# A change to a kernel

A Trainium2 kernel in Tile for eight cores. Each change is traced through the code before it is run; then its result is given, and at the end why.

## The inputs

From the reference program:

~~~python
kernel_name = 'mk_cond_seq_d1_seqx_r4_e9ce3f'
~~~

The reference program's inputs, by name, type and shape, before any split over the cores:

~~~text
x: bfloat16 [2, 1024, 288]
cond_1152: bfloat16 [2, 288]
L0_cond_w_adaln: bfloat16 [288, 1728]
L0_cond_b_adaln: bfloat16 [1728]
L0_cond_w_qkv: bfloat16 [288, 864]
L0_cond_b_qkv: bfloat16 [864]
L0_cond_w_proj: bfloat16 [288, 288]
L0_cond_b_proj: bfloat16 [288]
L0_cond_w_gate: bfloat16 [288, 4]
L0_cond_w1: bfloat16 [4, 288, 1152]
L0_cond_b1: bfloat16 [4, 1152]
L0_cond_w2: bfloat16 [4, 1152, 288]
L0_cond_b2: bfloat16 [4, 288]
~~~

## The kernel

This version passes the check below.

~~~python
from concourse import bass, mybir
F32 = mybir.dt.float32
F16 = mybir.dt.float16
BF16 = mybir.dt.bfloat16
I32 = mybir.dt.int32
U32 = mybir.dt.uint32
ACT = mybir.ActivationFunctionType
OP = mybir.AluOpType
ENG = mybir.EngineType
C = 288
KT = 3
KR = 96
NH = 16
HD = 18
NE = 4
HID = 1152
HT = 9
SHIFT = 40.0
LMIN = 1e-25
LMAX = 1e30
SM = HD ** -0.5
GRP = ((0, 6), (6, 6), (12, 4))
GOF = {h: (g, h - h0) for g, (h0, n) in enumerate(GRP) for h in range(h0, h0 + n)}
def input_shard_spec():
    return {"x": ("core_a", ("core_b", "hbm"), None), "cond_1152": ("core_a", None)}
def kernel(tc, ins, outs):
    nc = tc.nc
    out = outs[0]
    x, cond = ins["x"], ins["cond_1152"]
    w_ad, b_ad = ins["L0_cond_w_adaln"], ins["L0_cond_b_adaln"]
    w_qkv, b_qkv = ins["L0_cond_w_qkv"], ins["L0_cond_b_qkv"]
    w_pr, b_pr = ins["L0_cond_w_proj"], ins["L0_cond_b_proj"]
    w_gt = ins["L0_cond_w_gate"]
    w1, b1 = ins["L0_cond_w1"], ins["L0_cond_b1"]
    w2, b2 = ins["L0_cond_w2"], ins["L0_cond_b2"]
    def row(ap1d):
        return ap1d.rearrange("(o n) -> o n", o=1)
    def kr(t):
        return 97 if t == 0 else 96
    with (
        tc.sbuf_pool(name="cst", bufs=1) as cst,
        tc.sbuf_pool(name="wk", bufs=2) as wk,
        tc.sbuf_pool(name="pp", bufs=9) as pp,
        tc.psum_pool(name="ps", bufs=2) as ps,
        tc.manual_schedule(engines={ENG.PE, ENG.Activation, ENG.DVE, ENG.Pool, ENG.SP}),
    ):
        def work(name="w"):
            return ps.tile([128, 512], F32, name=name, tag="w", bufs=2)
        xs = cst.tile([128, 2, C], BF16, name="xs")
        nc.sync.dma_start(out=xs[:], in_=x.rearrange("o (p i) c -> p (o i) c", p=128))
        ccol = cst.tile([96, KT], BF16, name="ccol")
        nc.scalar.dma_start(out=ccol[:], in_=cond.rearrange("o (t k) -> k (o t)", k=96))
        wad = cst.tile([97, KT, 6 * C], BF16, name="wad")
        wadv = w_ad.rearrange("(t k) n -> k t n", k=KR)
        nc.sync.dma_start(out=wad[0:96, :, 0 : 2 * C], in_=wadv[:, :, 0 : 2 * C])
        nc.sync.dma_start(out=wad[96:97, 0, :], in_=row(b_ad))
        wq = cst.tile([97, KT, 3 * C], BF16, name="wq")
        nc.sync.dma_start(out=wq[0:96], in_=w_qkv.rearrange("(t k) n -> k t n", k=KR))
        nc.sync.dma_start(out=wq[96:97, 0, :], in_=row(b_qkv))
        nc.sync.dma_start(out=wad[0:96, :, 2 * C : 6 * C], in_=wadv[:, :, 2 * C : 6 * C])
        wp = cst.tile([97, KT, C], BF16, name="wp")
        nc.sync.dma_start(out=wp[0:96], in_=w_pr.rearrange("(t k) n -> k t n", k=KR))
        nc.sync.dma_start(out=wp[96:97, 0, :], in_=row(b_pr))
        wg = cst.tile([96, KT, NE], BF16, name="wg")
        nc.sync.dma_start(out=wg[:], in_=w_gt.rearrange("(t k) n -> k t n", k=KR))
        b2s = cst.tile([1, NE, C], BF16, name="b2s")
        nc.sync.dma_start(out=b2s[:], in_=b2.rearrange("(o e) n -> o e n", o=1))
        w1s = cst.tile([97, NE, KT, HID], BF16, name="w1s")
        w2s = [cst.tile([128, HT, C], BF16, name=f"w2_{e}") for e in range(NE)]
        warm = cst.tile([1, 1], F32, name="warm")
        nc.vector.memset(warm[:], 0.0)
        nc.scalar.activation(out=warm[:], in_=warm[:], func=ACT.Exp)
        pid = nc.vector.partition_id()
        nshift = cst.tile([128, 1], F32, name="nshift")
        nc.vector.memset(nshift[:], -SHIFT)
        ident = cst.tile([128, 128], F16, name="ident")
        nc.gpsimd.memset(ident[:], 1.0)
        nc.gpsimd.affine_select(
            out=ident[:], in_=ident[:], compare_op=OP.is_equal, fill=0.0, base=0,
            pattern=[[-1, 128]], channel_multiplier=1,
        )
        mask = cst.tile([128, 6], F16, name="mask")
        nc.gpsimd.memset(mask[:], 1.0)
        nc.gpsimd.affine_select(
            out=mask[:], in_=mask[:], compare_op=OP.is_ge, fill=0.0, base=0,
            pattern=[[-HD, 6]], channel_multiplier=1,
        )
        nc.gpsimd.affine_select(
            out=mask[:], in_=mask[:], compare_op=OP.is_ge, fill=0.0, base=HD - 1,
            pattern=[[HD, 6]], channel_multiplier=-1,
        )
        ones1 = cst.tile([1, 128], BF16, name="ones1")
        nc.vector.memset(ones1[:], 1.0)
        scol = cst.tile([97, KT, 128], F16, name="scol")
        nc.vector.memset(scol[96:97, 0, :], 1.0)
        hT = cst.tile([97, KT, 256], F16, name="hT")
        nc.vector.memset(hT[96:97, 0, :], 1.0)
        xnT = [cst.tile([97, KT, 128], F16, name=f"xnT{i}") for i in range(2)]
        aT = [cst.tile([97, KT, 128], F16, name=f"aT{i}") for i in range(2)]
        v_sb = [cst.tile([128, 2, NH, HD + 1], F16, name=f"v{j}") for j in range(4)]
        kT = [cst.tile([128, 3, 256], F16, name=f"kT{j}") for j in range(4)]
        vsend = cst.tile([128, 2, C], F16, name="vsend")
        allk = cst.tile([108, 8, 768], F16, name="allk")
        allv = cst.tile([128, 8, 2 * C], F16, name="allv")
        iota4 = cst.tile([128, NE], F32, name="iota4")
        onec = cst.tile([128, 1], F16, name="onec")
        nc.vector.memset(onec[:], 1.0)
        zz = cst.tile([128, NH * (HD + 1)], F16, name="zz")
        nc.vector.memset(zz[:], 0.0)
        def late_consts():
            for j in range(1, 4):
                nc.gpsimd.memset(kT[j][96:128], 0.0)
            for j in range(4):
                nc.gpsimd.memset(v_sb[j][:, :, :, HD : HD + 1], 1.0)
            for i in range(2):
                nc.gpsimd.memset(xnT[i][96:97, 0, :], 1.0)
                nc.gpsimd.memset(aT[i][96:97, 0, :], 1.0)
            for e in range(NE):
                nc.gpsimd.memset(iota4[:, e : e + 1], float(e))
        def late_weights():
            sink = cst.tile([1, 16], F16, name="sink")
            nc.sync.dma_start(out=sink[:], in_=allv[0:1, 0, 0:16])
            for e in range(NE):
                nc.sync.dma_start(out=w2s[e][:], in_=w2[e].rearrange("(p j) n -> p j n", p=128))
            for e in range(NE):
                nc.sync.dma_start(out=w1s[0:96, e], in_=w1[e].rearrange("(t k) n -> k t n", k=KR))
                nc.sync.dma_start(out=w1s[96:97, e, 0, :], in_=b1[e : e + 1, :])
        modc = cst.tile([96, 4, KT], F32, name="modc")
        scc = cst.tile([97, KT], F16, name="scc")
        nc.vector.memset(scc[96:97], 1.0)
        def silu():
            sth = wk.tile([96, KT], F32, name="sth")
            nc.scalar.activation(out=sth[:], in_=ccol[:], func=ACT.Tanh, scale=0.5)
            sth2 = wk.tile([96, KT], F32, name="sth2")
            nc.vector.tensor_scalar(out=sth2[:], in0=sth[:], scalar1=0.5, scalar2=0.5, op0=OP.mult, op1=OP.add)
            nc.vector.tensor_mul(out=scc[0:96], in0=sth2[:], in1=ccol[:])
        def mod_cols(parts, slot, name):
            pm = work(name)
            n = len(parts)
            for a, part in enumerate(parts):
                for ch in range(KT):
                    for t in range(KT):
                        c0 = part * C + ch * 96
                        nc.tensor.matmul(
                            pm[0:96, a * KT + ch : a * KT + ch + 1],
                            lhsT=wad[0 : kr(t), t, c0 : c0 + 96], rhs=scc[0 : kr(t), t : t + 1],
                            start=(t == 0), stop=(t == KT - 1),
                        )
            nc.vector.tensor_copy(out=modc[:, slot : slot + n], in_=pm[0:96, 0 : n * KT].rearrange("p (a t) -> p a t", a=n))
            nc.vector.tensor_scalar_add(out=modc[:, slot + 1], in0=modc[:, slot + 1], scalar1=1.0)
        half = cst.tile([128, 2], F32, name="half")
        nc.vector.memset(half[:], -0.5)
        euler = cst.tile([128, 1], F32, name="euler")
        nc.vector.memset(euler[:], 2.718281828459045)
        def rsqrt(y, v):
            nc.gpsimd.tensor_scalar(out=y, in0=v, scalar1=1e-6, scalar2=None, op0=OP.add)
            nc.gpsimd.tensor_tensor(out=y, in0=y, in1=half[:, 0 : y.shape[1]], op=OP.pow)
        def ln1():
            mvs = []
            for i in range(2):
                mv = wk.tile([128, 2], F32, name=f"mv{i}")
                st = wk.tile([128, 6], F32, name=f"st{i}", tag="st")
                nc.vector.bn_stats(out=st[:], in_=xs[:, i])
                nc.vector.bn_aggr(out=mv[:], in_=st[:])
                y = wk.tile([128, 1], F32, name=f"rs{i}")
                rsqrt(y[:], mv[:, 1:2])
                mvs.append((mv, y))
            silu()
            xh = [wk.tile([128, C], F16, name=f"xh{i}") for i in range(2)]
            for i in range(2):
                mv, y = mvs[i]
                nc.vector.tensor_scalar(out=xh[i][:], in0=xs[:, i], scalar1=mv[:, 0:1], scalar2=y[:], op0=OP.subtract, op1=OP.mult)
            mod_cols([0, 1], 0, "pm1")
            pt = [ps.tile([96, KT, 256], F16, name=f"pt{a}", tag="s", bufs=2) for a in range(2)]
            for i in range(2):
                for t in range(KT):
                    nc.tensor.transpose(pt[t // 2][:, t, i * 128 : (i + 1) * 128], xh[i][:, t * 96 : (t + 1) * 96], ident[:])
            for t in (2, 0, 1):
                o = hT[0:96, t]
                if t == 2:
                    nc.scalar.activation(out=o, in_=pt[1][:, t], func=ACT.Identity, scale=modc[:, 1, t : t + 1], bias=modc[:, 0, t : t + 1])
                else:
                    nc.vector.tensor_scalar(out=o, in0=pt[0][:, t], scalar1=modc[:, 1, t : t + 1], scalar2=modc[:, 0, t : t + 1], op0=OP.mult, op1=OP.add)
        qs = cst.tile([128, 3, 128], F16, name="qs")
        qbd = [cst.tile([128, NH, 128], F16, name=f"qbd{i}") for i in range(2)]
        def qk_mm(base, g, dst):
            c0 = base + GRP[g][0] * HD
            for t in range(KT):
                nc.tensor.matmul(dst, lhsT=wq[0 : kr(t), t, c0 : c0 + 128], rhs=hT[0 : kr(t), t], start=(t == 0), stop=(t == KT - 1))
        def q_group(g):
            n = GRP[g][1]
            pq = work(f"pq{g}")
            qk_mm(0, g, pq[:, 0:256])
            nc.vector.tensor_mul(
                out=qbd[0][:, GRP[g][0] : GRP[g][0] + n], in0=pq[:, 0:128].unsqueeze(1).broadcast_to([128, n, 128]),
                in1=mask[:, 0:n].unsqueeze(2).broadcast_to([128, n, 128]),
            )
            nc.vector.tensor_copy(out=qs[:, g], in_=pq[:, 128:256])
        def q_late(g):
            n = GRP[g][1]
            nc.vector.tensor_mul(
                out=qbd[1][:, GRP[g][0] : GRP[g][0] + n], in0=qs[:, g].unsqueeze(1).broadcast_to([128, n, 128]),
                in1=mask[:, 0:n].unsqueeze(2).broadcast_to([128, n, 128]),
            )
        pk12 = []
        def k_group(g):
            if g == 0:
                pk = work("pk0")
                qk_mm(C, 0, pk[:, 0:256])
                nc.scalar.copy(out=kT[0][:, 0], in_=pk[:, 0:256])
            elif g == 1:
                pk12.append(work("pk12"))
                qk_mm(C, 1, pk12[0][:, 0:256])
            else:
                qk_mm(C, 2, pk12[0][:, 256:512])
                nc.vector.tensor_copy(out=kT[0][:, 1:3].rearrange("p g n -> p (g n)"), in_=pk12[0][:])
        def v_tile(i):
            pv = work(f"pv{i}")
            for t in range(KT):
                nc.tensor.matmul(pv[:, 0:C], lhsT=hT[0 : kr(t), t, i * 128 : (i + 1) * 128], rhs=wq[0 : kr(t), t, 2 * C : 3 * C], start=(t == 0), stop=(t == KT - 1))
            nc.vector.tensor_copy(out=vsend[:, i], in_=pv[:, 0:C])
            nc.vector.tensor_copy(out=v_sb[0][:, i, :, 0:HD], in_=vsend[:, i].rearrange("p (h d) -> p h d", h=NH))
        def slot(j):
            return (pid // 4) * 4 + (pid + j) % 4
        def recv_k(j):
            nc.vector.tensor_copy(out=kT[j][0:108].rearrange("p g n -> p (g n)").unsqueeze(1), in_=allk[:, bass.ds(slot(j), 1)])
        def recv_v(j):
            nc.vector.tensor_copy(out=v_sb[j][:, :, :, 0:HD], in_=allv[:, bass.ds(slot(j), 1)].rearrange("p o (i h d) -> p (o i) h d", i=2, h=NH))
        gbc = cst.tile([128, 2, C], F32, name="gbc")
        wpg = cst.tile([97, KT, C], F16, name="wpg")
        def mod_rows(a, part):
            pg = work(f"pg{a}")
            for t in range(KT):
                nc.tensor.matmul(pg[:, 0:C], lhsT=scol[0 : kr(t), t], rhs=wad[0 : kr(t), t, part * C : (part + 1) * C], start=(t == 0), stop=(t == KT - 1))
            nc.vector.tensor_copy(out=gbc[:, a], in_=pg[:, 0:C])
        def scale_wp():
            for t in range(KT):
                nc.gpsimd.tensor_mul(out=wpg[0 : kr(t), t], in0=wp[0 : kr(t), t], in1=gbc[0 : kr(t), 0])
        w2g = [cst.tile([128, HT, C], F16, name=f"w2g_{e}") for e in range(NE)]
        b2g = cst.tile([1, NE, C], F16, name="b2g")
        gh = cst.tile([128, C], F16, name="gh")
        def scale_w2(eng, e, a, n=1):
            eng.tensor_mul(
                out=w2g[e][:, 3 * a : 3 * (a + n)], in0=w2s[e][:, 3 * a : 3 * (a + n)],
                in1=gh[:].unsqueeze(1).broadcast_to([128, 3 * n, C]),
            )
        def scale_b2():
            nc.vector.tensor_copy(out=gh[:], in_=gbc[:, 1])
            nc.gpsimd.tensor_mul(out=b2g[:], in0=b2s[:], in1=gh[0:1].unsqueeze(1).broadcast_to([1, NE, C]))
        def span(i, cs, gs=(0, 1, 2)):
            return [(i, h, kt) for c in cs for g in gs for kt in (2 * c, 2 * c + 1)
                    for h in range(GRP[g][0], GRP[g][0] + GRP[g][1])]
        own_b = span(1, (0,), (1, 2))
        tiles = (span(0, (0,), (0,)) + span(1, (0,), (0,)) + span(0, (0,), (1, 2)) + own_b[:4]
                 + span(0, (1, 2, 3)) + own_b[4:] + span(1, (1, 2, 3)))
        NU = len(tiles) // 8
        s_t, p_t = {}, {}
        def scores(u):
            s = ps.tile([128, 2, 4, 128], F32, name=f"s{u}", tag="s", bufs=2)
            tl = tiles[u * 8 : u * 8 + 8]
            for bk in range(2):
                b = tl[bk * 4 : bk * 4 + 4]
                a = 0
                while a < 4:
                    i, h, kt = b[a]
                    g, hl = GOF[h]
                    n = 1
                    while a + n < 4 and b[a + n][2] == kt and GOF[b[a + n][1]][0] == g and b[a + n][1] == h + n:
                        n += 1
                    nc.tensor.matmul(
                        s[:, bk, a : a + n].rearrange("p a q -> p (a q)"),
                        lhsT=kT[kt // 2][:, g, (kt % 2) * 128 : (kt % 2) * 128 + 128],
                        rhs=qbd[i][:, h : h + n].rearrange("p a q -> p (a q)"),
                        start=True, stop=True,
                    )
                    a += n
            s_t[u] = s
        def expu(u):
            p = pp.tile([128, 8, 128], BF16, name=f"p{u}", tag="p")
            nc.scalar.activation(out=p[:], in_=s_t.pop(u)[:].rearrange("p b a q -> p (b a) q"), func=ACT.Exp, scale=SM, bias=nshift[:])
            p_t[u] = p
        po = {}
        def zero_mm(dst, start):
            nc.tensor.matmul(dst[:].rearrange("p h d -> p (h d)"), lhsT=zz[:, 0:128], rhs=zz[:], start=start, stop=not start)
        def pvu(u):
            p = p_t.pop(u)
            last = u in (17, 31)
            for a, (i, h, kt) in enumerate(tiles[u * 8 : u * 8 + 8]):
                first = i not in po
                if first:
                    po[i] = ps.tile([128, NH, HD + 1], F32, name=f"po{i}", tag="o", bufs=2)
                    zero_mm(po[i], True)
                nc.tensor.matmul(po[i][:, h], lhsT=p[:, a], rhs=v_sb[kt // 2][:, kt % 2, h], start=False, stop=False)
            if last:
                zero_mm(po[i], False)
        x1 = cst.tile([128, 2, C], F32, name="x1")
        cw = cst.tile([128, 2, NE], F32, name="cw")
        st8 = {}
        def norm_o(i, src=None):
            o = po[i] if src is None else src
            rl = wk.tile([128, NH], F32, name=f"rl{i}", tag="rl")
            nc.vector.reciprocal(out=rl[:], in_=o[:, :, HD])
            at = wk.tile([128, C], F16, name=f"at{i}", tag="at")
            nc.vector.tensor_mul(
                out=at[:].rearrange("p (h d) -> p h d", h=NH), in0=o[:, :, 0:HD],
                in1=rl[:].unsqueeze(2).broadcast_to([128, NH, HD]),
            )
            st8["at", i] = at
        okc = cst.tile([128, 2], F16, name="okc")
        flag = cst.tile([1, 1], I32, name="flag")
        def check_l(i):
            ok = wk.tile([128, NH], F32, name=f"ok{i}", tag="ok")
            nc.vector.tensor_scalar(out=ok[:], in0=po[i][:, :, HD], scalar1=LMIN, scalar2=None, op0=OP.is_ge)
            nc.vector.scalar_tensor_tensor(out=ok[:], in0=po[i][:, :, HD], scalar=LMAX, in1=ok[:], op0=OP.is_le, op1=OP.mult)
            with nc.allow_low_precision("a count of at most 16 is exact"):
                nc.vector.reduce_sum(out=okc[:, i : i + 1], in_=ok[:], axis=mybir.AxisListType.X)
        def make_flag():
            pf = work("pf")
            for i in range(2):
                nc.tensor.matmul(pf[0:1, 0:1], lhsT=okc[:, i : i + 1], rhs=onec[:], start=(i == 0), stop=(i == 1))
            nc.vector.tensor_scalar(out=flag[:], in0=pf[0:1, 0:1], scalar1=2 * 128 * NH - 0.5, scalar2=None, op0=OP.is_lt)
        def safe_attention(i):
            po_s = ps.tile([128, NH, HD + 1], F32, name=f"pos{i}", tag="o", bufs=2)
            zero_mm(po_s, True)
            with tc.For_i(0, NH) as h:
                sc = ps.tile([128, 4, 256], F32, name=f"ss{i}", tag="s", bufs=2)
                for j in range(4):
                    nc.tensor.matmul(
                        sc[:, j], lhsT=qbd[i][:, bass.ds(h, 1)].rearrange("p o q -> p (o q)"),
                        rhs=kT[j][:, bass.ds((h * 11) // 64, 1)].rearrange("p o k -> p (o k)"), start=True, stop=True,
                    )
                m = wk.tile([128, 1], F32, name=f"m{i}", tag="m")
                nc.vector.reduce_max(out=m[:], in_=sc[:].rearrange("p j k -> p (j k)"), axis=mybir.AxisListType.X)
                nc.vector.tensor_scalar(out=m[:], in0=m[:], scalar1=-SM, scalar2=None, op0=OP.mult)
                p = pp.tile([128, 8, 128], F16, name=f"sp{i}", tag="p")
                nc.scalar.activation(out=p[:].rearrange("p a k -> p (a k)"), in_=sc[:].rearrange("p j k -> p (j k)"), func=ACT.Exp, scale=SM, bias=m[:])
                pt = ps.tile([128, 8, 128], F16, name=f"spt{i}", tag="w", bufs=2)
                for kt in range(8):
                    nc.tensor.transpose(pt[:, kt], p[:, kt], ident[:])
                pT = pp.tile([128, 8, 128], F16, name=f"spT{i}", tag="p")
                nc.vector.tensor_copy(out=pT[:], in_=pt[:])
                for kt in range(8):
                    nc.tensor.matmul(
                        po_s[:, bass.ds(h, 1)].rearrange("p o d -> p (o d)"), lhsT=pT[:, kt],
                        rhs=v_sb[kt // 2][:, kt % 2, bass.ds(h, 1)].rearrange("p o d -> p (o d)"), start=False, stop=False,
                    )
            zero_mm(po_s, False)
            norm_o(i, po_s)
            at_T(i)
        def at_T(i):
            pt = ps.tile([96, KT, 128], F16, name=f"pat{i}", tag="w", bufs=2)
            for t in range(KT):
                nc.tensor.transpose(pt[:, t], st8["at", i][:, t * 96 : (t + 1) * 96], ident[:])
            nc.vector.tensor_copy(out=aT[i][0:96], in_=pt[:])
        def proj(i):
            pj = work(f"pj{i}")
            for t in range(KT):
                nc.tensor.matmul(pj[:, 0:C], lhsT=aT[i][0 : kr(t), t], rhs=wpg[0 : kr(t), t], start=(t == 0), stop=(t == KT - 1))
            nc.vector.tensor_add(out=x1[:, i], in0=pj[:, 0:C], in1=xs[:, i])
            st = wk.tile([128, 6], F32, name=f"st2{i}", tag="st")
            nc.vector.bn_stats(out=st[:], in_=x1[:, i])
            mv = wk.tile([128, 2], F32, name=f"mv2{i}", tag="mv2")
            nc.vector.bn_aggr(out=mv[:], in_=st[:])
            y = wk.tile([128, 1], F32, name=f"y2{i}", tag="y2")
            rsqrt(y[:], mv[:, 1:2])
            xh = wk.tile([128, C], F16, name=f"xh2{i}", tag="xh2")
            nc.vector.tensor_scalar(out=xh[:], in0=x1[:, i], scalar1=mv[:, 0:1], scalar2=y[:], op0=OP.subtract, op1=OP.mult)
            st8["xh", i] = xh
        def xn_T(i):
            pt = ps.tile([96, KT, 128], F16, name=f"pt2{i}", tag="w", bufs=2)
            for t in range(KT):
                nc.tensor.transpose(pt[:, t], st8["xh", i][:, t * 96 : (t + 1) * 96], ident[:])
            for t in range(KT):
                nc.vector.tensor_scalar(out=xnT[i][0:96, t], in0=pt[:, t], scalar1=modc[:, 3, t : t + 1], scalar2=modc[:, 2, t : t + 1], op0=OP.mult, op1=OP.add)
        def gate_mm(i):
            pg = work(f"pgt{i}")
            for t in range(KT):
                nc.tensor.matmul(pg[:, 0:NE], lhsT=xnT[i][0:96, t], rhs=wg[:, t], start=(t == 0), stop=(t == KT - 1))
            lg = wk.tile([128, 8], F32, name=f"lg{i}", tag="lg")
            nc.vector.memset(lg[:], -3.0e38)
            nc.vector.tensor_copy(out=lg[:, 0:NE], in_=pg[:, 0:NE])
            m8 = wk.tile([128, 8], F32, name=f"m8{i}", tag="m8")
            nc.vector.max(out=m8[:], in_=lg[:])
            ix = wk.tile([128, 8], U32, name=f"ix{i}", tag="ix")
            nc.vector.max_index(out=ix[:], in_max=m8[:], in_values=lg[:])
            d = wk.tile([128, 1], F32, name=f"d{i}", tag="d")
            nc.vector.tensor_sub(out=d[:], in0=m8[:, 1:2], in1=m8[:, 0:1])
            ex = wk.tile([128, 1], F32, name=f"ex{i}", tag="ex")
            nc.gpsimd.tensor_tensor(out=ex[:], in0=euler[:], in1=d[:], op=OP.pow)
            ixf = wk.tile([128, 2], F32, name=f"ixf{i}", tag="ixf")
            nc.vector.tensor_copy(out=ixf[:], in_=ix[:, 0:2])
            st8["g", i] = (ixf, ex)
        def gate_fin(i):
            ixf, ex = st8["g", i]
            w = wk.tile([128, 2], F32, name=f"gw{i}", tag="gw")
            nc.vector.tensor_scalar(out=w[:, 0:1], in0=ex[:], scalar1=1.0, scalar2=None, op0=OP.add)
            nc.vector.reciprocal(out=w[:, 0:1], in_=w[:, 0:1])
            nc.vector.tensor_mul(out=w[:, 1:2], in0=w[:, 0:1], in1=ex[:])
            m0 = wk.tile([128, NE], F32, name=f"gm{i}", tag="gm")
            nc.vector.tensor_scalar(out=m0[:], in0=iota4[:], scalar1=ixf[:, 0:1], scalar2=w[:, 0:1], op0=OP.is_equal, op1=OP.mult)
            nc.vector.tensor_scalar(out=cw[:, i], in0=iota4[:], scalar1=ixf[:, 1:2], scalar2=w[:, 1:2], op0=OP.is_equal, op1=OP.mult)
            nc.vector.tensor_add(out=cw[:, i], in0=cw[:, i], in1=m0[:])
        hm = [cst.tile([128, NE * HT, 128], F16, name=f"hm{i}") for i in range(2)]
        pre = hm[1]
        def w1_tiles(i, dst, f0, n):
            for u in range(n):
                e, ht = divmod(f0 + u, HT)
                for t in range(KT):
                    nc.tensor.matmul(
                        dst[:, u], lhsT=w1s[0 : kr(t), e, t, ht : HID : HT], rhs=xnT[i][0 : kr(t), t],
                        start=(t == 0), stop=(t == KT - 1),
                    )
        acc = cst.tile([128, 2, C], F32, name="acc")
        ob = cst.tile([128, 2, C], BF16, name="ob")
        def gelu(i, f0, n, src):
            nc.scalar.activation(out=hm[i][:, f0 : f0 + n], in_=src, func=ACT.Gelu_apprx_tanh)
        def w2_expert(i, e):
            pw = work(f"pw2{i}{e}")
            nc.tensor.matmul(pw[:, 0:C], lhsT=ones1[:], rhs=b2g[:, e], start=True, stop=False)
            for ht in range(HT):
                nc.tensor.matmul(pw[:, 0:C], lhsT=hm[i][:, e * HT + ht], rhs=w2g[e][:, ht], start=False, stop=(ht == HT - 1))
            nc.vector.scalar_tensor_tensor(
                out=(acc if e < NE - 1 else ob)[:, i], in0=pw[:, 0:C], scalar=cw[:, i, e : e + 1],
                in1=(x1 if e == 0 else acc)[:, i], op0=OP.mult, op1=OP.add,
            )
        ln1()
        q_group(0)
        k_group(0)
        k_group(1)
        late_consts()
        q_late(0)
        scores(0)
        k_group(2)
        def exchange():
            with tc.collective(replica_groups=[list(range(8))], shared_outs=[allk[:], allv[:]], sems=2) as cc:
                inc = cc.remote_dma_broadcast_einops(
                    allk[:], kT[0][0:108].rearrange("p g n -> p (g n)"), remote_sem=cc.sems[0], repeat="R p f -> S p R f"
                )
                cc.wait_inc(cc.sems[0], inc, acquire=[allk[:]])
                yield
                inc = cc.remote_dma_broadcast_einops(
                    allv[:], vsend[:].rearrange("p i c -> p (i c)"), remote_sem=cc.sems[1], repeat="R p f -> S p R f"
                )
                cc.wait_inc(cc.sems[1], inc, acquire=[allv[:]])
            late_weights()
            yield
        def w1A(b):
            pw = ps.tile([128, 4, 128], F32, name=f"pwA{b}", tag="w", bufs=2)
            w1_tiles(0, pw, 4 * b, 4)
            nc.vector.tensor_copy(out=pre[:, 4 * b : 4 * b + 4], in_=pw[:])
        def w1_direct(i, f0, n):
            pw = ps.tile([128, 8, 128], F32, name=f"pwD{i}{f0}", tag="s", bufs=2)
            w1_tiles(i, pw, f0, n)
            return lambda: gelu(i, f0, n, pw[:, 0:n])
        hooks = {u: [] for u in range(NU)}
        ex = exchange()
        hooks[0] = [lambda: next(ex), lambda: q_group(1), lambda: q_group(2), lambda: v_tile(0), lambda: v_tile(1), lambda: next(ex)]
        hooks[1] = [lambda: q_late(1)]
        hooks[2] += [lambda: q_late(2), lambda: mod_cols([3, 4], 2, "pm2")]
        hooks[3] += [lambda: recv_k(1), lambda: recv_k(2), lambda: recv_k(3)]
        hooks[6] += [lambda: recv_v(1), lambda: recv_v(2), lambda: recv_v(3)]
        hooks[7] += [lambda: nc.vector.tensor_copy(out=scol[0:96], in_=scc[0:96].unsqueeze(2).broadcast_to([96, KT, 128]))]
        hooks[8] += [lambda: mod_rows(0, 2), scale_wp]
        hooks[10] += [lambda: mod_rows(1, 5), scale_b2]
        hooks[17] += [lambda: norm_o(0)]
        for u, e, a, n in ((11, 0, 0, 1), (12, 0, 1, 2), (13, 1, 0, 1), (14, 1, 1, 2), (15, 2, 0, 1), (16, 2, 1, 1), (17, 2, 2, 1)):
            hooks[u].append(lambda e=e, a=a, n=n: scale_w2(nc.vector, e, a, n))
        for a in range(3):
            hooks[17].append(lambda a=a: scale_w2(nc.gpsimd, 3, a))
        hooks[18] += [lambda: at_T(0), lambda: check_l(0)]
        hooks[20] += [lambda: proj(0)]
        hooks[23] += [lambda: xn_T(0)]
        hooks[24] += [lambda: gate_mm(0), lambda: gate_fin(0)]
        for b in range(6):
            hooks[24 + b].append(lambda b=b: w1A(b))
        npv = 0
        for u in range(NU):
            if u == 0:
                scores(1)
            expu(u)
            if u + 2 < NU:
                scores(u + 2)
            lag = 2 if u < 6 else (4 if u < 9 else 0)
            while npv <= u - lag:
                pvu(npv)
                npv += 1
            for f in hooks[u]:
                f()
        norm_o(1)
        check_l(1)
        gelu(0, 0, 8, pre[:, 0:8])
        pw3 = ps.tile([128, 8, 128], F32, name="pw3", tag="s", bufs=2)
        w1_tiles(0, pw3, 24, 8)
        make_flag()
        at_T(1)
        gelu(0, 8, 8, pre[:, 8:16])
        nc.vector.tensor_copy(out=pre[:, 24:32], in_=pw3[:])
        unsafe = nc.values_load(
            flag[:], engines=(ENG.PE, ENG.Activation, ENG.DVE, ENG.Pool, ENG.SP),
            skip_runtime_bounds_check_because="the flag is the result of a comparison, 0 or 1",
        )
        with tc.If(unsafe != 0):
            safe_attention(0)
            safe_attention(1)
            proj(0)
            xn_T(0)
            gate_mm(0)
            gate_fin(0)
            with tc.For_i(0, NE) as e:
                for h0, n in ((0, 4), (4, 4), (8, 1)):
                    pw = ps.tile([128, 8, 128], F32, name=f"pwS{h0}", tag="s", bufs=2)
                    for u in range(n):
                        for t in range(KT):
                            nc.tensor.matmul(
                                pw[:, u],
                                lhsT=w1s[0 : kr(t), bass.ds(e, 1), t, h0 + u : HID : HT].rearrange("p o k -> p (o k)"),
                                rhs=xnT[0][0 : kr(t), t], start=(t == 0), stop=(t == KT - 1),
                            )
                    nc.vector.tensor_copy(out=pre[:, bass.ds(e * HT + h0, n)], in_=pw[:, 0:n])
            gelu(0, 0, 8, pre[:, 0:8])
            gelu(0, 8, 8, pre[:, 8:16])
        gelu(0, 16, 8, pre[:, 16:24])
        gelu(0, 24, 8, pre[:, 24:32])
        w1_direct(0, 32, 4)()
        proj(1)
        w2_expert(0, 0)
        w2_expert(0, 1)
        xn_T(1)
        w2_expert(0, 2)
        gate_mm(1)
        gate_fin(1)
        w1_direct(1, 0, 8)()
        w1_direct(1, 8, 8)()
        w2_expert(0, 3)
        every = cst.tile([128, 2, 8, C], BF16, name="every")
        outv = out.rearrange("b t c -> (b t) c").rearrange("(r p i) c -> i p r c", r=8, p=128)
        with tc.collective(replica_groups=[list(range(8))], shared_outs=[every[:]], sems=2) as cc:
            def send(i):
                inc = cc.remote_dma_broadcast_einops(every[:, i], ob[:, i], remote_sem=cc.sems[i], repeat="R p f -> S p R f")
                cc.wait_inc(cc.sems[i], inc, acquire=[every[:, i]])
                nc.sync.dma_start(out=outv[i], in_=every[:, i])
            send(0)
            w1_direct(1, 16, 8)()
            w2_expert(1, 0)
            w1_direct(1, 24, 8)()
            w2_expert(1, 1)
            w1_direct(1, 32, 4)()
            w2_expert(1, 2)
            w2_expert(1, 3)
            send(1)
~~~

## The check

Each version is built for the chip and then run in the instruction-level simulator with its race detector on. The run must end, and the outputs must be finite and agree with the reference within bounds. A version can fail by a data race, a semaphore race, a deadlock, NaN or inf, wrong values, a read of memory that it has not written, or a refusal by the build. The simulator fills memory that was never written with NaN and refuses most reads of bytes that still belong to an earlier tile. Tile gives a tile its slot at its first write; tiles of one tag take their slots in the order in which the code first writes them, while other ready work may be reordered; a deadlock over slots is found when the kernel is built.

## Change 1, to the kernel above

~~~diff
--- before.py
+++ after.py
@@ -209,7 +209,7 @@
                 qk_mm(C, 0, pk[:, 0:256])
                 nc.scalar.copy(out=kT[0][:, 0], in_=pk[:, 0:256])
             elif g == 1:
-                pk12.append(work("pk12"))
+                pk12.append(ps.tile([128, 512], F32, name="pk12", tag="o", bufs=2))
                 qk_mm(C, 1, pk12[0][:, 0:256])
             else:
                 qk_mm(C, 2, pk12[0][:, 256:512])
@@ -402,26 +402,26 @@
             nc.vector.tensor_add(out=cw[:, i], in0=cw[:, i], in1=m0[:])
         hm = [cst.tile([128, NE * HT, 128], F16, name=f"hm{i}") for i in range(2)]
         pre = hm[1]
-        def w1_tiles(i, dst, f0, n):
+        def w1_tiles(i, dst, f0, n, o=0):
             for u in range(n):
                 e, ht = divmod(f0 + u, HT)
                 for t in range(KT):
                     nc.tensor.matmul(
-                        dst[:, u], lhsT=w1s[0 : kr(t), e, t, ht : HID : HT], rhs=xnT[i][0 : kr(t), t],
+                        dst[:, o + u], lhsT=w1s[0 : kr(t), e, t, ht : HID : HT], rhs=xnT[i][0 : kr(t), t],
                         start=(t == 0), stop=(t == KT - 1),
                     )
         acc = cst.tile([128, 2, C], F32, name="acc")
         ob = cst.tile([128, 2, C], BF16, name="ob")
         def gelu(i, f0, n, src):
             nc.scalar.activation(out=hm[i][:, f0 : f0 + n], in_=src, func=ACT.Gelu_apprx_tanh)
-        def w2_expert(i, e):
-            pw = work(f"pw2{i}{e}")
-            nc.tensor.matmul(pw[:, 0:C], lhsT=ones1[:], rhs=b2g[:, e], start=True, stop=False)
+        def w2_expert(i, e, c0=0, c1=C):
+            pw = work(f"pw2{i}{e}{c0}")
+            nc.tensor.matmul(pw[:, c0:c1], lhsT=ones1[:], rhs=b2g[:, e, c0:c1], start=True, stop=False)
             for ht in range(HT):
-                nc.tensor.matmul(pw[:, 0:C], lhsT=hm[i][:, e * HT + ht], rhs=w2g[e][:, ht], start=False, stop=(ht == HT - 1))
+                nc.tensor.matmul(pw[:, c0:c1], lhsT=hm[i][:, e * HT + ht], rhs=w2g[e][:, ht, c0:c1], start=False, stop=(ht == HT - 1))
             nc.vector.scalar_tensor_tensor(
-                out=(acc if e < NE - 1 else ob)[:, i], in0=pw[:, 0:C], scalar=cw[:, i, e : e + 1],
-                in1=(x1 if e == 0 else acc)[:, i], op0=OP.mult, op1=OP.add,
+                out=(acc if e < NE - 1 else ob)[:, i, c0:c1], in0=pw[:, c0:c1], scalar=cw[:, i, e : e + 1],
+                in1=(x1 if e == 0 else acc)[:, i, c0:c1], op0=OP.mult, op1=OP.add,
             )
         ln1()
         q_group(0)
@@ -431,6 +431,7 @@
         q_late(0)
         scores(0)
         k_group(2)
+        q_group(1)
         def exchange():
             with tc.collective(replica_groups=[list(range(8))], shared_outs=[allk[:], allv[:]], sems=2) as cc:
                 inc = cc.remote_dma_broadcast_einops(
@@ -438,6 +439,8 @@
                 )
                 cc.wait_inc(cc.sems[0], inc, acquire=[allk[:]])
                 yield
+                v_tile(0)
+                v_tile(1)
                 inc = cc.remote_dma_broadcast_einops(
                     allv[:], vsend[:].rearrange("p i c -> p (i c)"), remote_sem=cc.sems[1], repeat="R p f -> S p R f"
                 )
@@ -454,11 +457,12 @@
             return lambda: gelu(i, f0, n, pw[:, 0:n])
         hooks = {u: [] for u in range(NU)}
         ex = exchange()
-        hooks[0] = [lambda: next(ex), lambda: q_group(1), lambda: q_group(2), lambda: v_tile(0), lambda: v_tile(1), lambda: next(ex)]
-        hooks[1] = [lambda: q_late(1)]
-        hooks[2] += [lambda: q_late(2), lambda: mod_cols([3, 4], 2, "pm2")]
+        hooks[0] = [lambda: next(ex), lambda: q_group(2)]
+        hooks[1] = [lambda: next(ex), lambda: q_late(1)]
         hooks[3] += [lambda: recv_k(1), lambda: recv_k(2), lambda: recv_k(3)]
         hooks[6] += [lambda: recv_v(1), lambda: recv_v(2), lambda: recv_v(3)]
+        hooks[8] += [lambda: mod_cols([3, 4], 2, "pm2")]
+        hooks[10] += [lambda: q_late(2)]
         hooks[7] += [lambda: nc.vector.tensor_copy(out=scol[0:96], in_=scc[0:96].unsqueeze(2).broadcast_to([96, KT, 128]))]
         hooks[8] += [lambda: mod_rows(0, 2), scale_wp]
         hooks[10] += [lambda: mod_rows(1, 5), scale_b2]
@@ -468,16 +472,19 @@
         for a in range(3):
             hooks[17].append(lambda a=a: scale_w2(nc.gpsimd, 3, a))
         hooks[18] += [lambda: at_T(0), lambda: check_l(0)]
-        hooks[20] += [lambda: proj(0)]
-        hooks[23] += [lambda: xn_T(0)]
-        hooks[24] += [lambda: gate_mm(0), lambda: gate_fin(0)]
+        hooks[19] += [lambda: proj(0)]
+        hooks[22] += [lambda: xn_T(0)]
+        hooks[23] += [lambda: gate_mm(0), lambda: gate_fin(0)]
         for b in range(6):
-            hooks[24 + b].append(lambda b=b: w1A(b))
+            hooks[23 + b].append(lambda b=b: w1A(b))
         npv = 0
         for u in range(NU):
             if u == 0:
                 scores(1)
             expu(u)
+            if u == 17:
+                pvu(npv)
+                npv += 1
             if u + 2 < NU:
                 scores(u + 2)
             lag = 2 if u < 6 else (4 if u < 9 else 0)
@@ -486,15 +493,15 @@
                 npv += 1
             for f in hooks[u]:
                 f()
+        check_l(1)
         norm_o(1)
-        check_l(1)
         gelu(0, 0, 8, pre[:, 0:8])
         pw3 = ps.tile([128, 8, 128], F32, name="pw3", tag="s", bufs=2)
-        w1_tiles(0, pw3, 24, 8)
+        w1_tiles(0, pw3, 24, 4)
         make_flag()
+        w1_tiles(0, pw3, 28, 4, 4)
         at_T(1)
         gelu(0, 8, 8, pre[:, 8:16])
-        nc.vector.tensor_copy(out=pre[:, 24:32], in_=pw3[:])
         unsafe = nc.values_load(
             flag[:], engines=(ENG.PE, ENG.Activation, ENG.DVE, ENG.Pool, ENG.SP),
             skip_runtime_bounds_check_because="the flag is the result of a comparison, 0 or 1",
@@ -508,7 +515,7 @@
             gate_fin(0)
             with tc.For_i(0, NE) as e:
                 for h0, n in ((0, 4), (4, 4), (8, 1)):
-                    pw = ps.tile([128, 8, 128], F32, name=f"pwS{h0}", tag="s", bufs=2)
+                    pw = ps.tile([128, 4, 128], F32, name=f"pwS{h0}", tag="w", bufs=2)
                     for u in range(n):
                         for t in range(KT):
                             nc.tensor.matmul(
@@ -517,10 +524,11 @@
                                 rhs=xnT[0][0 : kr(t), t], start=(t == 0), stop=(t == KT - 1),
                             )
                     nc.vector.tensor_copy(out=pre[:, bass.ds(e * HT + h0, n)], in_=pw[:, 0:n])
+            w1_tiles(0, pw3, 24, 8)
             gelu(0, 0, 8, pre[:, 0:8])
             gelu(0, 8, 8, pre[:, 8:16])
         gelu(0, 16, 8, pre[:, 16:24])
-        gelu(0, 24, 8, pre[:, 24:32])
+        gelu(0, 24, 8, pw3[:])
         w1_direct(0, 32, 4)()
         proj(1)
         w2_expert(0, 0)
@@ -532,19 +540,21 @@
         w1_direct(1, 0, 8)()
         w1_direct(1, 8, 8)()
         w2_expert(0, 3)
-        every = cst.tile([128, 2, 8, C], BF16, name="every")
+        every = [cst.tile([128, 8, C], BF16, name="every0")] + [cst.tile([128, 8, C // 2], BF16, name=f"every{a}") for a in (1, 2)]
         outv = out.rearrange("b t c -> (b t) c").rearrange("(r p i) c -> i p r c", r=8, p=128)
-        with tc.collective(replica_groups=[list(range(8))], shared_outs=[every[:]], sems=2) as cc:
-            def send(i):
-                inc = cc.remote_dma_broadcast_einops(every[:, i], ob[:, i], remote_sem=cc.sems[i], repeat="R p f -> S p R f")
-                cc.wait_inc(cc.sems[i], inc, acquire=[every[:, i]])
-                nc.sync.dma_start(out=outv[i], in_=every[:, i])
-            send(0)
+        with tc.collective(replica_groups=[list(range(8))], shared_outs=[t[:] for t in every], sems=3) as cc:
+            def send(k, i, c0, c1):
+                inc = cc.remote_dma_broadcast_einops(every[k][:], ob[:, i, c0:c1], remote_sem=cc.sems[k], repeat="R p f -> S p R f")
+                cc.wait_inc(cc.sems[k], inc, acquire=[every[k][:]])
+                nc.sync.dma_start(out=outv[i][:, :, c0:c1], in_=every[k][:])
+            send(0, 0, 0, C)
             w1_direct(1, 16, 8)()
             w2_expert(1, 0)
             w1_direct(1, 24, 8)()
             w2_expert(1, 1)
             w1_direct(1, 32, 4)()
             w2_expert(1, 2)
-            w2_expert(1, 3)
-            send(1)
+            w2_expert(1, 3, 0, C // 2)
+            send(1, 1, 0, C // 2)
+            w2_expert(1, 3, C // 2, C)
+            send(2, 1, C // 2, C)
~~~

### Trace

1. The diff, hunk by hunk.
- `pk12` moves from PSUM tag "w" to tag "o".
- `w1_tiles` gains an offset `o`, and `w2_expert` gains columns `c0:c1`.
- `q_group(1)` moves before the exchange; both `v_tile` calls move inside the generator, after its first `yield`.
- The second `next(ex)` moves to `hooks[1]`, `mod_cols([3, 4])` to 8 and `q_late(2)` to 10.
- `proj(0)`, `xn_T(0)`, `gate_mm(0)`, `gate_fin(0)` and the `w1A` calls each come one hook earlier.
- At u=17 an extra `pvu(npv)` precedes `scores(19)`.
- `check_l(1)` and `norm_o(1)` swap. `pw3` is filled in two halves, stays in PSUM across the `If`, and is read by `gelu(0, 24, 8, pw3[:])`.
- `pwS` moves from "s" to "w" with 4 columns of 128.
- `every` becomes three tiles, with three semaphores and three sends.

2. PSUM banks. A tag "s" slot is 2·4·128·4 = 4096 bytes, two banks, and two slots take 4. Tag "w" takes 2 banks. Tag "o" held 16·19·4 = 1216 bytes, padded to one bank; `pk12` is 512·4 = 2048 bytes, still one bank. The total is 4+2+2 = 8, the whole of PSUM and no more.

3. Could `pk12` starve `po` of a slot? First writes in "o" go `pk12`, `po0`, `po1`, then `pos0`, `pos1`. The only reader of `pk12` is the `tensor_copy` into `kT[0][:, 1:3]` in `k_group(2)`, written before the unit loop. `po1` first appears in `pvu(1)`, far later. `pk12` is released by then. Its second `start=True` at columns 256:512 clears the bank's bits, but the first group has stopped, and the Trainium skill's PSUM page says that bits, not data, are cleared. Closed.

4. Are the q and k operands ready for each unit? `tiles` runs 12 + 12 + 20 + 4 + 96 + 16 + 96 = 256, so NU = 32.
- Units 0 to 2 use group 0 only, and `q_late(0)` precedes `scores(0)`.
- Unit 3, emitted at u=1, takes i=0 heads 6..11 and needs `q_group(1)`, which now precedes the exchange.
- Unit 4, at u=2, reaches heads 12..15 and needs `q_group(2)`, in `hooks[0]`.
- Unit 5, at u=3, takes i=1 heads 6..9 and needs `q_late(1)`, in `hooks[1]`.
- Unit 18 takes `own_b[4:12]`, still group 1. Unit 19 is the first with i=1 group 2, and it is emitted at u=17. `q_late(2)` is written at `hooks[10]` and reads `qs[:, 2]`, a bufs=1 buffer of its own.
All writers precede their readers in the code.

5. Is V ready? With lag 2, `pvu(0)` is written at u=2. `v_sb[0]` is written by `v_tile` within the second `next(ex)` in `hooks[1]`, and its ones column by `late_consts`. `vsend` is written by the same `v_tile` calls directly before the broadcast that reads it. `recv_v` stays in `hooks[6]`, after the `wait_inc` that acquires `allv`; the first unit needing `v_sb[1]` is 6, run at u=9 or later. Closed.

6. Can the longer collective region hang? Between the two `next(ex)` calls now stand `q_group(2)`, `expu(1)` and `scores(3)`. None reads `allk` or `allv`. Each core's K send reads only its own `kT[0]`, and its V send only what its own `v_tile` calls wrote, so whichever engine carries `wait_inc` for K, no core's K send waits on a peer's V. `late_weights` follows the region as before, and its sink DMA reads `allv` after the acquire. No cycle is found.

7. The moved `mod_cols`: it writes `modc[:, 2:4]`, first read by `xn_T(0)` at hook 22. Hook 8 comes first. It reads `scc` and `wad`, never overwritten. `proj(0)` at 19 needs `aT[0]` from hook 18 and `wpg` from hook 8. `gate_mm(0)` at 23 follows `xn_T(0)` at 22; `w1A(0)` at 23 is appended after the gate calls, and `w1A(5)` falls at 28, below 32.

8. The extra `pvu` at u=17. At the end of u=16 with lag 0, `npv` is 17. `expu(17)` has set `p_t[17]`, so `pvu(17)` finds it, closes `po[0]` and sets `npv` to 18; the later `while 18 <= 17` does nothing. `norm_o(0)` in `hooks[17]` follows. No unit is skipped or repeated, and u=31 runs `pvu(31)`.

9. `pw3`: the first `w1_tiles` fills columns 0..3 with features 24..27, bank 0; the second, with o=4, fills 4..7 with 28..31, bank 1. Then `gelu` reads all eight into `hm[0][:, 24:32]`: right indices. Each start/stop group ends before the next opens in its bank, so the clear harms none.

10. Does holding `pw3` across the `If` starve tag "s"? Inside, `ss0` and `ss1` need one slot each in turn. `s31` is released by `expu(31)`, so one slot is free; each iteration's `sc` is read by `reduce_max` and the Exp before the next, and `ss0` is finished before `ss1`. The three `pwS` tiles that used "s" now use "w": 4·128·4 = 2048 bytes, n at most 4, two slots recycled by the copies. After the `If`, `w1_direct(0, 32, 4)` takes the other "s" slot. No deadlock.

11. Would the unsafe branch leave old values in `pw3`? `w1_tiles(0, pw3, 24, 8)` stands inside the branch after `xn_T(0)`, with the new `xnT[0]`. Correct on both paths. `pre[:, 24:32]` is no longer written on the safe path; does any line read it there? The `gelu` calls read `pre` 0:8, 8:16 and 16:24 only, and `hm[1]` 24:32 is later written by `w1_direct(1, 24, 8)` before `w2_expert(1, 2)`. Closed.

12. The split expert: columns 0:144 and 144:288 of `pw`, `b2g`, `w2g`, `acc` and `ob` agree, each half opened by the bias matmul with `start=True` in its own "w" tile. DVE reads one PSUM operand and writes SBUF: legal.

13. The sends: `every[k]` is [128, 8, 288] or [128, 8, 144], the source [128, f], so the einops shapes match. Bytes per partition are 4608 + 2304 + 2304 = 9216, equal to 2·8·288·2. Each send has its own semaphore, `cc.sems[0..2]`, so no wait can be met by another's increments. The second half writes `ob[:, 1, 144:288]` while send 1 reads 0:144: disjoint. Output stores cover columns 0:144 and 144:288, disjoint; their 288-byte runs are under the 512 bytes that the Trainium skill's DMA page gives for line rate, where it says that the engine does read-modify-write. No bytes are shared between the stores.

14. Weighing: no fault was found. The riskiest new access is the read of `pw3` after the `If`; the refill line inside the branch and the free second "s" slot close it. Forecast: the version passes, with a small doubt about the collective's handling of half-width sends and three semaphores.

Verdict before the run: it passes the check (chance of passing: 85 in 100).

### Result

The version passed the check.

## Why change 1 passed

A near version deadlocked:

~~~text
concourse.bass_interp.DeadlockException: Deadlock detected!
Tile pwS0_1184 (needed by I-1172, BassTileLoopBlock from kernel.py::516) is waiting for a slot of tag 's' of pool 'ps' (bufs=2); only 1 of that tag's slots is held (by pw3_977), but this control-flow block can't start until as many are free as its body uses.
If the tiles on a line above must be live at the same time, raise bufs= for their tag or give some of them another tag.
Core 0, ins I-1217, InstMatmult from kernel.py::409 deadlocked waiting for instruction I-1172, BassTileLoopBlock from kernel.py::516 to start in instruction I-1217
[cut]
~~~

From that version to this one:

~~~diff
--- before.py
+++ after.py
@@ -516,5 +516,5 @@
             with tc.For_i(0, NE) as e:
                 for h0, n in ((0, 4), (4, 4), (8, 1)):
-                    pw = ps.tile([128, 8, 128], F32, name=f"pwS{h0}", tag="s", bufs=2)
+                    pw = ps.tile([128, 4, 128], F32, name=f"pwS{h0}", tag="w", bufs=2)
                     for u in range(n):
                         for t in range(KT):
~~~

The riskiest place is `pw3`. It used to be emptied before the flag was loaded, by `nc.vector.tensor_copy(out=pre[:, 24:32], in_=pw3[:])`. That line is gone, and `gelu(0, 24, 8, pw3[:])` after the `If` is now the last reader, so `pw3` keeps one of the two "s" slots through the whole branch.

The rule comes from the message, here for a control-flow block whose body uses no tile that already holds a slot of the tag: it cannot start until as many slots of that tag are free as its body uses. In the near version the `For_i(0, NE)` body took `pwS0`, `pwS4` and `pwS8` from "s", with `bufs=2`. The message reports one "s" slot held, by `pw3_977`, and the loop block waiting. The reader that frees `pw3` stands after that loop, so the wait cannot end.

Here `pw = ps.tile([128, 4, 128], F32, name=f"pwS{h0}", tag="w", bufs=2)` takes those tiles out of "s". Each is 4·128·4 = 2048 bytes, one bank, and n is at most 4. Every "w" tile written earlier has its reader before the loop, so both "w" slots can come free. The attention loops each write one "s" tile name in their body, `ss0` or `ss1`, which the other "s" slot serves. On the unsafe path `w1_tiles(0, pw3, 24, 8)` refills `pw3` before the gelu.

On a chip. No chip run of this version is shown, and a pass in the simulator leaves that open.

The trace in hindsight. The forecast was right. Step 10 decided it: it named `pw3` held across the `If` and the move of `pwS` to "w". It did not state the message's rule that a block waits until as many slots are free as its body uses, but its slot counts fit it. Step 8 says "lag 0, `npv` is 17" after u=16, which recounts correctly. Step 14's open doubt about half-width sends and three semaphores is settled for the checker by the pass. Steps 6 and 13 hold: each send has its own semaphore, and `wait_inc` by default executes nothing, so the K wait holds no engine.

To carry over. When a change keeps a PSUM tile live across a control-flow block, count, for each block inside whose body uses no tile that already holds a slot of that tile's tag, the slots of the tag that the block uses against those left free, since by the message Tile starts such a block only when that many are free.
